# A change to a kernel

A Trainium2 kernel in raw Bass. Each change is traced through the code before it is run; then its result is given, and at the end why.

## The inputs

From the reference program:

~~~python
kernel_name = 'mk_gps_d1_gnn_r32_2ffeb4'
~~~

The reference program's inputs, by name, type and shape:

~~~text
x: float32 [512, 1024]
src: int32 [8192]
dst: int32 [8192]
L0_gnn_W_hh: float32 [2048, 1024]
L0_gnn_b_hh: float32 [1024]
L0_gnn_W_oo: float32 [2048, 1024]
L0_gnn_b_oo: float32 [1024]
L0_gnn_W_ho: float32 [2048, 1024]
L0_gnn_b_ho: float32 [1024]
L0_gnn_W_a: float32 [1024, 1]
L0_gnn_b_a: float32 [1]
L0_gnn_W_hn: float32 [2048, 1024]
L0_gnn_b_hn: float32 [1024]
L0_gnn_W_on: float32 [2048, 1024]
L0_gnn_b_on: float32 [1024]
L0_mix_w_qkv: float32 [1024, 3072]
L0_mix_b_qkv: float32 [3072]
L0_mix_w_proj: float32 [1024, 1024]
L0_mix_b_proj: float32 [1024]
L0_ffn_ln1_g: float32 [1024]
L0_ffn_ln1_b: float32 [1024]
L0_ffn_w1: float32 [128, 1024]
L0_ffn_b1: float32 [128]
L0_ffn_ln2_g: float32 [128]
L0_ffn_ln2_b: float32 [128]
L0_ffn_w2: float32 [1024, 128]
L0_ffn_b2: float32 [1024]
~~~

## The kernel

This version passes the check below. Parts that the changes do not touch are left out, as marked.

~~~python
import numpy as np
import concourse.bass as bass
from concourse import mybir
F32 = mybir.dt.float32
F32R = mybir.dt.float32r
BF16 = mybir.dt.bfloat16
FP16 = mybir.dt.float16
I32 = mybir.dt.int32
U32 = mybir.dt.uint32
ALU = mybir.AluOpType
ACT = mybir.ActivationFunctionType
AX = mybir.AxisListType
RMAX = bass.bass_isa.ReduceOp.max
RADD = bass.bass_isa.ReduceOp.add
P = 128
N = 512
D = 1024
H = 128
HEADS = 16
HD = D // HEADS
MT = N // P
KT = D // P
CW = 512
HALF = KT * CW // 2
E = 8192
ET = E // P
E_HH, E_OO = 256, 1280
T_HO = (E - E_HH - E_OO) // P
T_OO = E_OO // P
T_RAW = T_HO + T_OO
# ... lines 31 to 36 left out
LN_EPS = 1e-5
ROUND = 12582912.0
# ... lines 39 to 45 left out
BIASED = sorted(BIAS_ROW)
# ... lines 47 to 63 left out
T_EARLY = 36
SLOTS = 8
LAG = 2
SECOND = 2
LOADED = 4
# ... lines 69 to 76 stand in the diff
DEN8 = {(Q1, 0, 2): 0, (HN0, 1, 0): 1}
KV_AT = {(K1, 0, 0): 0, (Q0, 0, 0): 1}
def build(nc, x, src, dst, wt, bias_rows, bq, w_a, b_a, ln1_g, ln1_b, w1, b1, ln2_g, ln2_b, w2, b2, out):
    xn_d = nc.dram_tensor("xn_scratch", (MT, P, D), F32, kind="Internal").ap()
    table_d = nc.dram_tensor("edge_tables", (2 * 2 * N, D), F32, kind="Internal").ap()
    table_tiles = table_d.rearrange("(b m p) d -> b m p d", m=MT, p=P)
    top_d = nc.dram_tensor("node_top", (MT, P, D), F32, kind="Internal").ap()
    mix_d = nc.dram_tensor("mix_out", (MT, P, D), F32, kind="Internal").ap()
# ... lines 85 to 90 left out
    def sb(name, shape, dt, at=None):
        size = int(np.prod(shape[1:])) * mybir.dt.size(dt)
        return nc.alloc_sbuf_tensor_at(name, shape, dt, offset=region(size) if at is None else at)
# ... lines 94 to 103 left out
    w1_raw = sb("w1_raw", [P, D], F32, at_b)
    w2_raw = sb("w2_raw", [P, KT, H], F32, at_b + 4096)
    wq_tmp = sb("wq_tmp", [P, D], F32, at_b + 8192)
    feat_raw = sb("feat_raw", [P, 2, 2, D], F32, at_b)
    feat_dst_hi = sb("feat_dst_hi", [P, KT, E_HH], F32R, at_b)
    feat_dst_lo = sb("feat_dst_lo", [P, KT, E_HH], F32R, at_b + 8192)
    kbuf = sb("kbuf", [P, MT, CW], F32, at_b)
    vbuf = sb("vbuf", [P, MT, 4, P + 1], F32, at_b + 8192)
    qT1 = sb("qT1", [P, 4, N], F32, at_b)
    xn_raw = sb("xn_raw", [P, MT, D], F32, at_b)
    top = sb("top", [P, MT, D], F32, at_b)
    q8 = [sb(f"q8_{m}", [P, D], BF16, at_b + 4096 * m) for m in range(MT)]
    q8T = [sb(f"q8T_{m}", [P, KT, P], BF16, at_b + 4096 * m + 2048) for m in range(MT)]
    at_edge = region(4096 + 2048)
    wa_bc = sb("wa_bc", [P, D], F32, at_edge)
# ... lines 119 to 129 left out
    rows = sb("gathered_rows", [P, SLOTS, D], F32, at_big)
    dst_rows = sb("gathered_dst", [P, SECOND, D], F32, at_big + SLOTS * 4096)
# ... lines 132 to 138 left out
    x2 = sb("x2", [P, MT, D], F32, at_big)
    hbuf = sb("hbuf", [P, MT, D], F32, at_big + 16384)
# ... lines 141 to 162 left out
    g1_bc = sb("g1_bc", [P, D], F32, at_q)
    bb1_bc = sb("bb1_bc", [P, D], F32, at_q + 4096)
# ... lines 165 to 167 left out
    at_kv = region(8192)
    feat_src_lo = sb("feat_src_lo", [P, KT, E_HH], F32R, at_kv)
    tmp = sb("tmp", [P, 2, N], F32, at_kv)
    before16 = sb("before16", [P, P], FP16, at_kv)
    ones16 = sb("ones16", [P, P], FP16, at_kv + 256)
# ... lines 173 to 179 stand in the diff
    at_braw = region(2048)
    sel8 = sb("sel8", [P, 4, P], F32R, at_braw)
    q2 = [sb(f"q2_{m}", [P, H], BF16, at_braw + 512 * m) for m in range(MT)]
    q2T = [sb(f"q2T_{m}", [P, P], BF16, at_braw + 512 * m + 256) for m in range(MT)]
    at_bhl = region(4096)
    bias_bc = sb("bias_bc", [P, CW], F32, at_bhl)
# ... lines 186 to 189 left out
    iota = sb("iota", [P, N], FP16)
    ks8 = sb("ks8", [P, KT * 8], F32)
    rz = sb("rz", [P, N], F32, at_run + 2048)[64:72, :]
    z0 = sb("z0", [P, KT, P], F32, at_bhl)
# ... lines 194 to 196 left out
    zeros = sb("zeros", [P, P], FP16)
    w1T = sb("w1T", [P, KT, H], BF16)
    w2T = sb("w2T", [P, D], BF16)
    src_i = sb("src_i", [P, ET], I32)
    dst_i = sb("dst_i", [P, ET], I32)
    src_f = sb("src_f", [P, UT], F32)
    dst_f = sb("dst_f", [P, UT], F32)
    src_row = sb("src_row", [P, T_GATHERED], I32)
    dst_row = sb("dst_row", [P, T_GATHERED], I32)
    block_i = sb("block_i", [P, T_GATHERED], I32)
# ... lines 207 to 210 left out
    mx_e = sb("max_of_edge", [P, UT], F32)
    ex = sb("ex", [P, UT], F32)
    ex16 = sb("ex16", [P, UT], FP16)
    ex_hi = sb("ex_hi", [P, UT], F32)
    ex_lo = sb("ex_lo", [P, UT], F32)
# ... lines 216 to 222 stand in the diff
    wsum = sb("wsum", [P, 2], F32)
    wtot = sb("wtot", [P, 2], F32)
    wmean = sb("wmean", [P, 2], F32)
    wscale = sb("wscale", [P, 2], F32)
    wback = sb("wback", [P, 2], F32)
    mv2 = sb("mv2", [P, MT, 2], F32)
    bank_low = nc.alloc_psum_tensor("bank_low", [P, NB, CW], F32)
    bank_high = nc.alloc_psum_tensor("bank_high", [P, NB, CW], F32)
    bank = [t[:, i, :] for t in (bank_low, bank_high) for i in range(NB)]
    def sem(name):
        return nc.alloc_semaphore(name)
# ... lines 234 to 298 left out
    A_lo_done = sem("A_lo_done")
# ... lines 300 to 302 left out
    z0_done = sem("z0_done")
    bhn1_loaded = sem("bhn1_loaded")
    xnr_loaded = sem("xnr_loaded")
    xn_hi_done = sem("xn_hi_done")
    xn_lo_done = sem("xn_lo_done")
    x_part_loaded = sem("x_part_loaded")
# ... lines 309 to 318 stand in the diff
    y_psum = sem("y_psum")
    y_read = sem("y_read")
    gelu_done = sem("gelu_done")
    q2_ready = sem("q2_ready")
    q2T_psum = sem("q2T_psum")
# ... lines 324 to 331 left out
    xT, feat_src, feat_dst = ([[t[:, k, :] for k in range(KT)] for t in pair]
                              for pair in ((xT_hi, xT_lo), (feat_src_hi, feat_src_lo), (feat_dst_hi, feat_dst_lo)))
    oT = [[t[:, :] for t in half] for half in (oT_hi, oT_lo)]
    one_up = iota[:, 1:P + 1]
# ... lines 336 to 346 left out
    def use_of(kind, a, j):
        return USES.index((kind, a, j))
# ... lines 349 to 383 left out
    def _(sp):
        def load_x(m):
            sp.dma_start(x_in[:, m, :], x[m]).then_inc(x_loaded[m], 16)
        def load_half(c, h):
            sp.dma_start(raw[:, h, :], wt[WEIGHTS[c], :, h * HALF:(h + 1) * HALF]).then_inc(raw_loaded[h], 16)
        def load_bias(c):
            if c in BIASED:
                sp.wait_ge(seeded, seeds_to(c)) if seeds_to(c) else None
                sp.dma_start(bias_bc[:, :], bias_rows[BIAS_ROW[c], 0].partition_broadcast(P)).then_inc(bias_loaded, 16)
        def store(slot, dram, ready):
            sp.wait_ge(*ready)
            sp.dma_start(dram, stage[:, slot, :]).then_inc(stage_stored[slot], 16)
        def load_x_part(c):
            col = 0 if c == PR0 else CW
            if c == PR0:
                sp.wait_ge(oT_lo_done, KT)
            else:
                sp.wait_ge(x_added, MT)
            for m in range(MT):
                sp.dma_start(x_part[:, m, :], x[m, :, col:col + CW]).then_inc(x_part_loaded, 16)
# ... lines 404 to 409 left out
        sp.dma_start(w1_raw[:, :], w1).then_inc(w12_loaded, 16)
        sp.dma_start(w2_raw[:, :, :], w2).then_inc(w12_loaded, 16)
        for h in range(2):
            sp.wait_ge(w_lo_done, h + 1)
            load_half(1, h)
        for m in range(MT):
            sp.wait_ge(xn_ready, m + 1)
            sp.dma_start(xn_d[m], xn[:, m, :]).then_inc(xn_stored, 16)
        def load_next(c, h):
            sp.wait_ge(w_lo_done, 2 * (c - 1) + h + 1)
            load_half(c, h)
        for c in range(TABLES):
            load_next(c + 2, 0)
            load_bias(c + 1)
            for m in range(MT):
                store(m % 2, table_tiles[2 * (c // 4) + 1 - c % 4 // 2, m, :, (c % 2) * CW:(c % 2 + 1) * CW], was_read(c, m))
            load_next(c + 2, 1)
        for c in range(TABLES, BON0):
# ... lines 428 to 432 left out
            if c == HN1:
                sp.wait_ge(prod_ready, FIRST[HN1] + HEAD)
                for m in range(MT):
                    sp.dma_start(xn_raw[:, m, :], xn_d[m]).then_inc(xnr_loaded, 16)
            if c in STORED:
                dram = mix_d if c in (PR0, PR1) else top_d
                col = 0 if c in (HN0, ON0, PR0) else CW
                for i, m in enumerate(ROWS[c]):
                    store((stored_no(c) + i) % 2, dram[m, :, col:col + CW], was_read(c, i))
# ... lines 442 to 446 left out
        for s in range(2):
            sp.wait_ge(stage_stored[s], 16 * (stored_no(ON1 + 1) // 2))
        sp.wait_ge(xn_lo_done, KT)
        for m in range(MT):
            sp.dma_start(top[:, m, :], top_d[m]).then_inc(top_loaded, 16)
        for m in range(MT):
            sp.wait_ge(z_psum, m + 1)
            sp.dma_start(x2[:, m, :], mix_d[m]).then_inc(mix_loaded[m], 16)
# ... lines 455 to 461 stand in the diff
        for h in range(2):
            sp.wait_ge(prod_ready, FIRST[BON0] + 5 + HEAD)
            sp.dma_start(bhn1[:, h, :], wt[BHN1, :, h * HALF:(h + 1) * HALF]).then_inc(bhn1_loaded, 16)
        for j, m in enumerate(ORDER):
            sp.wait_ge(o_done, 2 * (j + 1))
            sp.dma_start(out[m], hbuf[:, m, :]).then_inc(out_stored, 16)
        sp.wait_ge(out_stored, 16 * MT)
    @block.gpsimd
    def _(pool):
        pool.memset(ident[:, :], 0.0).then_inc(pool_step, 1)
        pool.memset(ident16[:, :], 0.0).then_inc(pool_step, 1)
        pool.iota(iota[:, :], pattern=[[1, N]], base=0, channel_multiplier=0,
                  allow_small_or_imprecise_dtypes=True).then_inc(consts_ready, 1)
        pool.memset(nhalf[:, :], -0.5).then_inc(consts_ready, 1)
# ... lines 476 to 492 left out
        for m in range(MT):
            pool.wait_ge(rstd_asked, m + 1)
            pool.tensor_tensor(sm[:, 1, m:m + 1], sm[:, 0, m:m + 1], nhalf[:, 0:1], ALU.pow).then_inc(rstd_done, 1)
# ... lines 496 to 500 left out
        for side, index in enumerate((src_i, dst_i)):
            for u in range(2):
                pool.indirect_dma_start(
                    feat_raw[:, side, u, :], None, xn_d.rearrange("m p d -> (m p) d"),
                    bass.IndirectOffsetOnAxis(ap=index[:, T_RAW + u:T_RAW + u + 1].bitcast(U32), axis=0),
# ... lines 506 to 508 left out
        def gather(t, dest, index, landed, op=ALU.bypass):
            nodes = 2 * N if t < S_HO else 4 * N
            pool.indirect_dma_start(
                dest, None, table_d[0:nodes, :],
                bass.IndirectOffsetOnAxis(ap=index[:, t:t + 1].bitcast(U32), axis=0), compute_op=op,
            ).then_inc(landed, 16)
        pool.wait_ge(idx_ready, 5)
        for t in range(T_GATHERED + LAG):
# ... lines 517 to 519 left out
            if t < T_GATHERED:
# ... lines 521 to 524 left out
                if t in ADDED_HERE:
                    n = ADDED_HERE.index(t)
# ... lines 527 to 532 left out
                pool.wait_ge(src_landed[s], 16 * (u // SLOTS + 1))
                gather(u, rows[:, s, :], dst_row, dst_landed[s], ALU.add)
        pool.wait_ge(edge_max, UT)
        pool.wait_ge(att_psum, KT)
        pool.partition_all_reduce(m_bc[:, :], run[:, :], P, RMAX).then_inc(max_done, 1)
# ... lines 538 to 551 stand in the diff
        act.dma_start(src_i[:, :], src).then_inc(small_loaded, 16)
        act.dma_start(dst_i[:, :], dst).then_inc(small_loaded, 16)
        act.dma_start(bq_sb[:, :], bq).then_inc(small_loaded, 16)
        act.dma_start(ba_sb[:, :], b_a.partition_broadcast(P)).then_inc(small_loaded, 16)
        act.dma_start(wa_bc[:, :], w_a.partition_broadcast(P)).then_inc(small_loaded, 16)
        steps = [0]
        def step(ins):
            steps[0] += 1
            ins.then_inc(act_step, 1)
            act.wait_ge(act_step, steps[0])
        def hi_half(c, h):
# ... lines 563 to 569 left out
            act.activation(w_half(c, h)[0], raw[:, h, :], ACT.Copy).then_inc(w_hi_done, 1)
        def transposed_hi(m):
            for g in range(2):
                act.wait_ge(xT_psum, 2 * m + g + 1)
                act.activation(piece(xT_hi, m, g), piece_psum(m, g), ACT.Copy).then_inc(xT_hi_done, 1)
        act.wait_ge(raw_loaded[0], 16)
        act.activation(w_hi[:, 0, :], raw[:, 0, :], ACT.Copy).then_inc(w_hi_done, 1)
        transposed_hi(0)
        act.wait_ge(raw_loaded[1], 16)
        act.activation(w_hi[:, 1, :], raw[:, 1, :], ACT.Copy).then_inc(w_hi_done, 1)
        transposed_hi(1)
        transposed_hi(2)
        def evac_stage(n, slot, free, b):
# ... lines 583 to 585 left out
            act.activation(stage[:, slot, :], bank[b][:, :], ACT.Copy).then_inc(evac_done, 1)
        def seed(c, i):
            for nc_, ni in seeds.get((c, i), ()):
                act.wait_ge(bias_loaded, 16 * (BIASED.index(nc_) + 1))
                act.wait_ge(*was_read(*bank_free[nc_, ni]))
                act.activation(bank[bank_of[nc_, ni]][:, :], bias_bc[:, :], ACT.Copy).then_inc(seeded, 1)
# ... lines 592 to 601 left out
        def split_feat(side):
            dest = (feat_src_hi, feat_dst_hi)[side]
            act.wait_ge(feat_psum, side + 1)
            for b in range(4):
                act.activation(dest[:, 2 * b:2 * b + 2, :].rearrange("p k e -> p (k e)"), bank[4 + b][:, :], ACT.Copy).then_inc(feat_hi_done, 1)
# ... lines 607 to 609 left out
        def copy_mlp_weights():
            for n, (b, dest) in enumerate(((4, w1T[:, :, :].rearrange("p k h -> p (k h)")), (5, w2T[:, :]))):
                act.wait_ge(wqT_psum, n + 1)
                act.activation(dest, bank[b][:, :].bitcast(BF16), ACT.Copy).then_inc(wqT_done, 1)
        def positive_part(c, i, use, dest, **by):
# ... lines 615 to 620 left out
            act.activation(dest, ps, ACT.Relu, bias=by.get("pos", 0.0)).then_inc(evac_done, 1)
            act.activation(t, t, ACT.Exp, scale=-1.0).then_inc(kq_exp_done, 1)
        def copy_kv(a):
            act.wait_ge(kv_psum, a + 1)
            act.wait_ge(kv_cleared, 1)
            for b in range(2):
                pv = bank[6 + b][:, :].rearrange("p (j e) -> p j e", j=2)
                for g in range(2):
                    r = slice(64 * g, 64 * g + 64)
                    act.activation(kvb[r, 4 * a + 2 * b:4 * a + 2 * b + 2, r], pv[r, :, r], ACT.Copy).then_inc(kvb_done, 1)
        def attend(a, j):
# ... lines 632 to 634 left out
            act.activation(tmp[:, u % 2, :], bank[6 + j % 2][:, :], ACT.Copy).then_inc(zb_copied, 1)
            act.wait_ge(tmp_used, u + 1)
            act.activation(oT_hi[4 * a + j][:, :], qT[a][:, j, :], ACT.Copy).then_inc(oT_hi_done, 1)
        act.wait_ge(dve_consts, 2)
        for c in range(TABLES, BON0):
# ... lines 640 to 657 left out
            for i, m in enumerate(ROWS[c]):
# ... lines 659 to 661 left out
                elif c in (V0, V1):
                    act.wait_ge(prod_ready, n + 1 + HEAD)
                    act.activation(vbuf[:, m, :, 0:P], bank[bank_of[c, i]][:, :].rearrange("p (j e) -> p j e", j=4), ACT.Copy).then_inc(evac_done, 1)
# ... lines 665 to 674 left out
            if c == ON0:
                act.wait_ge(xnr_loaded, 16 * MT)
                act.wait_ge(edge_dot, T_GATHERED)
                for k in range(KT):
                    act.activation(xn_hi[k][:, :, :], xn_raw[:, :, k * P:(k + 1) * P], ACT.Copy).then_inc(xn_hi_done, 1)
# ... lines 680 to 685 left out
        hi_half(BON1, 0)
        hi_half(BON1, 1)
        act.wait_ge(A_psum, 1)
        for b in range(NB):
            act.activation(A_raw[:, b, :], bank[4 + b][:, :], ACT.Copy, accum_out=den[:, b:b + 1]).then_inc(A_copied, 1)
# ... lines 691 to 696 stand in the diff
            act.activation(z0[:, k, :], bank[4 + k % 4][:, 0:P], ACT.Copy).then_inc(z0_done, 1)
        def copy_qT(j):
            act.wait_ge(qT_psum, j + 1)
            act.activation(q8T[ORDER[j]][:, :, :].rearrange("p k h -> p (k h)"), bank[4][:, :].bitcast(BF16), ACT.Copy).then_inc(qT_done, 1)
        def gelu(j):
            y = y1[ORDER[j]][:, :]
            act.wait_ge(y_read, j + 1)
            act.activation(y, y, ACT.Gelu).then_inc(gelu_done, 1)
# ... lines 705 to 716 stand in the diff
        copy_q2T(2)
        gelu(3)
        copy_q2T(3)
    @block.vector
    def _(dve):
        steps = [0]
        asked = [0]
        def step(ins):
            steps[0] += 1
            ins.then_inc(dve_step, 1)
            dve.wait_ge(dve_step, steps[0])
        def ask(ins):
            asked[0] += 1
            ins.then_inc(rstd_asked, 1)
            return asked[0]
        dve.memset(f32(sel8[64:128, :, :]), 0.0)
        dve.memset(ones16[:, :], 1.0)
        dve.memset(first_tile[:, 0, 0:1], 0.0)
        dve.memset(first_tile[:, 0, 1:2], float(S_HO))
        dve.memset(seg_ends[:, 0:1], 0.0)
        dve.memset(zeros[:, :], 0.0).then_inc(dve_consts, 1)
# ... lines 738 to 743 stand in the diff
            v, y, a, r = (sm[:, i, m:m + 1] for i in range(4))
            step(dve.tensor_tensor(a, y, y, ALU.mult))
            step(dve.tensor_tensor(a, a, v, ALU.mult))
            step(dve.tensor_scalar(a, a, -0.5, 1.5, ALU.mult, ALU.add))
            step(dve.tensor_tensor(r, y, a, ALU.mult))
            dve.tensor_scalar(xn[:, m, :], x_in[:, m, :], mv[:, m, 0:1], r, ALU.subtract, ALU.mult).then_inc(xn_ready, 1)
        def statistics(m):
# ... lines 751 to 753 left out
            step(dve.bn_aggr(mv[:, m, :], stats[:, m, :, :]))
            ask(dve.tensor_scalar(sm[:, 0, m:m + 1], mv[:, m, 1:2], LN_EPS, None, ALU.add))
        def lo_half(c, h):
            hi, lo = w_half(c, h)
            dve.wait_ge(w_hi_done, 2 * c + h + 1)
            dve.tensor_tensor(lo, raw[:, h, :], f32(hi), ALU.subtract).then_inc(w_lo_done, 1)
        def lo_first(h):
            dve.wait_ge(w_hi_done, h + 1)
            dve.tensor_tensor(w_lo[:, h, :], raw[:, h, :], f32(w_hi[:, h, :]), ALU.subtract).then_inc(w_lo_done, 1)
        def transposed_lo(m):
            for g in range(2):
                dve.wait_ge(xT_hi_done, 2 * m + g + 1)
                dve.tensor_tensor(piece(xT_lo, m, g), piece_psum(m, g), f32(piece(xT_hi, m, g)), ALU.subtract).then_inc(xT_lo_done, 1)
        def count_segments():
# ... lines 768 to 770 left out
            for b in range(1, NB):
                last = dve.tensor_scalar(above[:, b - 1, :], dst_raw[:, :], float(b * P), None, ALU.is_ge)
            step(last)
            dve.tensor_scalar(in_block[:, 0, :], above[:, 0, 0:T_RAW], -1.0, 1.0, ALU.mult, ALU.add)
            for b in range(1, NB - 1):
                dve.tensor_tensor(in_block[:, b, :], above[:, b - 1, 0:T_RAW], above[:, b, 0:T_RAW], ALU.subtract)
# ... lines 777 to 780 left out
            for k, last in enumerate((T_HO - 1, T_RAW - 1)):
                ins = dve.tensor_copy(ends[:, :, k], counted[:, :, last])
            step(ins)
            dve.tensor_tensor(seg_rows[:, :], seg_ends[:, 1:2 * NB + 1], seg_ends[:, 0:2 * NB], ALU.subtract).then_inc(seg_ready, 1)
        def place_edges():
# ... lines 786 to 794 left out
            for b in range(NB):
                for k, cols in enumerate((slice(0, T_HO), slice(T_HO, T_RAW))):
                    last = dve.scalar_tensor_tensor(out=placed[:, b, cols], in0=counted[:, b, cols], scalar=seg_offset[:, 2 * b + k:2 * b + k + 1],
# ... lines 798 to 810 left out
        def place_rows(t, n):
            cols = slice(t, t + n)
            first, w, values = (0, S_HO, ho_values[:, cols]) if t < T_HO else (S_HO, S_OO, oo_values[:, t - T_HO:t - T_HO + n])
            same = same_tile[:, 0:n, 0:w]
            dve.tensor_tensor(hot_place[:, cols, :], along(one_up, n, P), spread(place_no[:, cols], n, P), ALU.is_equal).then_inc(place_ready, 1)
            step(dve.tensor_tensor(same, along(iota[:, first:first + w], n, w), spread(tile_no[:, cols], n, w), ALU.is_equal))
            dve.tensor_tensor(values[:, :, 0, :], same, spread(src_raw[:, cols], n, w), ALU.mult).then_inc(place_ready, 1)
            dve.tensor_tensor(values[:, :, 1, :], same, spread(dst_1[:, cols], n, w), ALU.mult).then_inc(place_ready, 1)
            dve.wait_ge(place_ready, 3 * (t // PLACE + 1))
        def read_places():
            for k, (first, w) in enumerate(((0, S_HO), (S_HO, S_OO))):
                for b in range(1, NB):
                    edge = first_tile[:, b, k:k + 1]
                    if b == 1:
                        ins = dve.tensor_scalar(block_f[:, first:first + w], iota[:, first:first + w], edge, None, ALU.is_ge)
                    else:
                        ins = dve.scalar_tensor_tensor(out=block_f[:, first:first + w], in0=iota[:, first:first + w], scalar=edge,
# ... lines 828 to 831 left out
            for k, (first, w) in enumerate(((0, S_HO), (S_HO, S_OO))):
                cols, at = slice(first, first + w), 2 * first
                dve.tensor_copy(src_f[:, cols], bank[6][:, at:at + w])
                dve.tensor_scalar(src_row[:, cols], bank[6][:, at:at + w], float(2 * k * N), None, ALU.add).then_inc(idx_ready, 1)
                step(dve.tensor_scalar(dst_sorted[:, cols], bank[6][:, at + w:at + 2 * w], 1.0, None, ALU.mult))
                dve.tensor_scalar(dst_row[:, cols], dst_sorted[:, cols], 1.0, float((2 * k + 1) * N - 1), ALU.max, ALU.add).then_inc(idx_ready, 1)
            dve.scalar_tensor_tensor(out=dst_f[:, 0:T_GATHERED], in0=block_f[:, :], scalar=-float(P), in1=dst_sorted[:, :],
                                     op0=ALU.mult, op1=ALU.add).then_inc(idx_ready, 1)
# ... lines 840 to 856 left out
        dve.tensor_scalar(nbq[:, :], bq_sb[:, :], -1.0, None, ALU.mult).then_inc(dve_consts, 1)
# ... lines 858 to 879 left out
        for n, (w, dest) in enumerate(((w1_raw[:, :], w1T[:, :, :].rearrange("p k h -> p (k h)")), (w2_flat, w2T[:, :]))):
            step(dve.tensor_scalar(wq_tmp[:, :], w, wscale[:, n:n + 1], ROUND, ALU.mult, ALU.add))
            step(dve.tensor_scalar(wq_tmp[:, :], wq_tmp[:, :], ROUND + 1.0, ROUND - 1.0, ALU.min, ALU.max))
            ins = dve.tensor_scalar(dest, wq_tmp[:, :], ROUND, None, ALU.subtract)
            ins.then_inc(wq_done, 1)
# ... lines 885 to 889 left out
        def load_blocks(t):
            cols = block_i[0:1, t:t + LOADED]
# ... lines 892 to 917 left out
        def mask_others(t):
            w, nodes = (P, one_up) if t < T_GATHERED else (N, iota[:, :])
            dve.tensor_scalar(other[:, t % 2, 0:w], nodes, dst_f[:, t:t + 1], NEG, ALU.not_equal, ALU.mult).then_inc(edge_mask, 1)
# ... lines 921 to 938 left out
        def split_feat(side):
            dest, hi = ((feat_src_lo, feat_src_hi), (feat_dst_lo, feat_dst_hi))[side]
            for b in range(4):
                dve.wait_ge(feat_hi_done, 4 * side + b + 1)
                two = (slice(None), slice(2 * b, 2 * b + 2), slice(None))
                dve.tensor_tensor(dest[two].rearrange("p k e -> p (k e)"), bank[4 + b][:, :],
                                  f32(hi[two]).rearrange("p k e -> p (k e)"), ALU.subtract).then_inc(feat_lo_done, 1)
# ... lines 946 to 981 left out
        def attend(a, j):
            u = use_of("z", a, j)
            dve.wait_ge(zb_copied, 4 * a + j + 1)
            dve.tensor_tensor(qT[a][:, j, :], bank[4 + j % 2][:, :], tmp[:, u % 2, :], ALU.mult).then_inc(tmp_used, 1)
            dve.wait_ge(oT_hi_done, 4 * a + j + 1)
            dve.tensor_tensor(oT_lo[4 * a + j][:, :], qT[a][:, j, :], f32(oT_hi[4 * a + j][:, :]), ALU.subtract).then_inc(oT_lo_done, 1)
        def invert_den(a):
# ... lines 989 to 994 left out
            dve.tensor_tensor(rz_hl[96:104, :], rz, f32(rz_hl[64:72, :]), ALU.subtract).then_inc(rz_done, 1)
# ... lines 996 to 1001 left out
        def take_maximum(t, thrown_away):
# ... lines 1003 to 1009 left out
            dve.scalar_tensor_tensor(out=thrown_away[:, 0:w], in0=nodes, scalar=dst_f[:, t:t + 1], in1=best,
                                     op0=ALU.is_equal, op1=ALU.mult, accum_out=mx_e[:, t:t + 1]).then_inc(mx_gathered, 1)
# ... lines 1012 to 1017 left out
        for c in range(TABLES, ON1 + 1):
# ... lines 1019 to 1058 left out
            if c == ON0:
                for k in range(KT):
                    dve.wait_ge(xn_hi_done, k + 1)
                    dve.tensor_tensor(xn_lo[k][:, :, :], xn_raw[:, :, k * P:(k + 1) * P], f32(xn_hi[k][:, :, :]), ALU.subtract).then_inc(xn_lo_done, 1)
        lo_half(BON0, 1)
        def exponents(a, b):
            cols = slice(a, b)
            dve.wait_ge(mx_gathered, b + 2)
            step(dve.tensor_scalar(mx_e[:, cols], mx_e[:, cols], ba_sb[:, 0:1], None, ALU.add))
            step(dve.scalar_tensor_tensor(out=ex[:, cols], in0=logit[:, cols], scalar=ba_sb[:, 0:1], in1=mx_e[:, cols], op0=ALU.add, op1=ALU.subtract))
            dve.tensor_scalar(ex[:, cols], ex[:, cols], 0.0, None, ALU.min).then_inc(ex_asked, 1)
            dve.wait_ge(ex_done, 1 if a == 0 else 2)
            step(dve.tensor_copy(ex16[:, cols], ex[:, cols]))
            step(dve.tensor_copy(ex_hi[:, cols], ex16[:, cols]))
            step(dve.tensor_tensor(ex_lo[:, cols], ex[:, cols], ex_hi[:, cols], ALU.subtract))
        def hot_rows(t, s):
            if t >= 2:
                dve.wait_ge(hot_used, t - 1)
            w, nodes = (P, one_up) if t < T_GATHERED else (N, iota[:, :])
            dve.tensor_scalar(hot_src[:, s, :], iota[:, :], src_f[:, t:t + 1], None, ALU.is_equal).then_inc(hot_done, 1)
            dve.tensor_scalar(hot_hi[:, s, 0:w], nodes, dst_f[:, t:t + 1], ex_hi[:, t:t + 1], ALU.is_equal, ALU.mult).then_inc(hot_done, 1)
            dve.tensor_scalar(hot_lo[:, s, 0:w], nodes, dst_f[:, t:t + 1], ex_lo[:, t:t + 1], ALU.is_equal, ALU.mult).then_inc(hot_done, 1)
# ... lines 1081 to 1090 left out
        for h in range(2):
            dve.wait_ge(w_hi_done, 2 * BON1 + h + 1)
            hi, lo = w_half(BON1, h)
            for part in range(2):
                cols = slice(part * HALF // 2, (part + 1) * HALF // 2)
                ins = dve.tensor_tensor(lo[:, cols], raw[:, h, cols], f32(hi[:, cols]), ALU.subtract)
                if part:
                    ins.then_inc(w_lo_done, 1)
# ... lines 1099 to 1101 left out
        for b in range(NB):
# ... lines 1103 to 1105 left out
            dve.tensor_scalar(A_raw[:, b, :], A_raw[:, b, :], rden[:, b:b + 1], None, ALU.mult).then_inc(A_scaled, 1)
        for s in range(MT):
            dve.wait_ge(A_hi_done, s + 1)
            dve.tensor_tensor(AT_lo[:, s, :], bank[s][:, :], f32(AT_hi[:, s, :]), ALU.subtract).then_inc(A_lo_done, 1)
        for k in range(KT):
# ... lines 1111 to 1128 stand in the diff
            return sm[:, i, m:m + 1]
        def rstd_wait(n):
            dve.wait_ge(rstd_done, n)
        def quantise(h, amax_col, scale_col, back_col, m, which, dest):
# ... lines 1133 to 1138 stand in the diff
            return dve.tensor_scalar(dest, h, ROUND + 127.0, ROUND, ALU.min, ALU.subtract)
        def asked_no(m, which):
            return MT + POWERS.index((m, which)) + 1
# ... lines 1142 to 1164 stand in the diff
            dve.scalar_tensor_tensor(out=y1[m][:, :], in0=bank[5][:, 0:H], scalar=small(6, m), in1=b1_bc[:, :], op0=ALU.mult,
                                     op1=ALU.add).then_inc(y_read, 1)
        def norm_hidden(j):
            m = ORDER[j]
            y, yn = y1[m][:, :], y2[m][:, :]
# ... lines 1170 to 1172 left out
            ask(dve.tensor_scalar(small(8, m), mv2[:, m, 1:2], LN_EPS, None, ALU.add))
            step(dve.scalar_tensor_tensor(out=yn, in0=y, scalar=mv2[:, m, 0:1], in1=g2_bc[:, :], op0=ALU.subtract, op1=ALU.mult))
        def quantise_hidden(j):
            m = ORDER[j]
            yn = y2[m][:, :]
            rstd_wait(asked_no(m, "r3"))
            step(dve.scalar_tensor_tensor(out=yn, in0=yn, scalar=small(9, m), in1=bb2_bc[:, :], op0=ALU.mult, op1=ALU.add))
# ... lines 1180 to 1186 stand in the diff
                dve.scalar_tensor_tensor(out=hbuf[:, m, col], in0=bank[7 if c == 0 else 3][:, :], scalar=small(12, m),
# ... lines 1188 to 1222 stand in the diff
        pe.sem_inc(prod_ready, HEAD)
        pe.wait_ge(consts_ready, 6)
        pe.wait_ge(dve_consts, 1)
        def transpose_rows(m):
            pe.wait_ge(xn_ready, m + 1)
            if m >= 2:
                pe.wait_ge(xT_lo_done, 2 * (m - 1))
            for k in range(KT):
                ins = pe.transpose(piece_psum(m, k // 4)[:, k % 4, :], xn[:, m, k * P:(k + 1) * P], ident[:, :])
                if k % 4 == 3:
                    ins.then_inc(xT_psum, 1)
        def split_product(dest, pairs, start, stop):
            last = None
            for i, (lh, ll, rh, rl) in enumerate(pairs):
                last_one = stop and i == len(pairs) - 1
                pe.matmul(dest, lh, rh, start=start and i == 0, stop=False, skip_group_check=True)
                pe.matmul(dest, lh, rl, start=False, stop=False, skip_group_check=True)
                last = pe.matmul(dest, ll, rh, start=False, stop=last_one, skip_group_check=True)
            return last
        def half_product(b, c, h, m, lhs, start, stop, each_k=None):
            hi, lo = w_half(c, h)
            for k in range(4 * h, 4 * h + 4):
                if each_k:
                    each_k(k)
                cols = slice((k % 4) * CW, (k % 4 + 1) * CW)
                pair = (lhs[0][k][:, m * P:(m + 1) * P], lhs[1][k][:, m * P:(m + 1) * P], hi[:, cols], lo[:, cols])
                last = split_product(bank[b][:, :], [pair], start and k % 4 == 0, stop and k % 4 == 3)
            return last
        def half_product_q(b, c, h, i):
            hi, lo = w_half(c, h)
            pairs = []
            for k in range(4 * h, 4 * h + 4):
                cols = slice((k % 4) * CW + i * P, (k % 4) * CW + (i + 1) * P)
                pairs.append((hi[:, cols], lo[:, cols], xT_hi[:, k, :], xT_lo[:, k, :]))
            return split_product(bank[b][:, :], pairs, h == 0, h == 1)
        def first_chunk():
            for m in range(MT):
                pe.wait_ge(evac_done, m + 1)
                for h in range(2):
                    last = half_product(m, 0, h, m, xT, h == 0, h == 1, lambda k: wait_first(m, k))
                    if m == MT - 1 and h == 0:
                        last.then_inc(first_halves, 1)
                last.then_inc(prod_ready, 1)
        def chunk_product(c, lhs, before=None):
            for h in range(2):
                pe.wait_ge(w_lo_done, 2 * c + h + 1)
                for i, m in enumerate(ROWS[c]):
# ... lines 1270 to 1272 left out
                    if c in (Q0, Q1):
                        last = half_product_q(b, c, h, i)
                    else:
                        last = half_product(b, c, h, m, lhs, h == 0 and c not in BIASED and c not in (HHB0, HHB1),
                                            h == 1 and c not in (HHT0, HHT1), before if i == 0 else None)
                    if h:
                        last.then_inc(prod_ready, 1)
                    elif i == len(ROWS[c]) - 1:
                        last.then_inc(first_halves, 1)
# ... lines 1282 to 1287 left out
        def transpose_feat(side):
# ... lines 1289 to 1293 left out
            for k in range(KT):
                for u in range(2):
                    ins = pe.transpose(bank[4 + k // 2][:, (k % 2) * E_HH + u * P:(k % 2) * E_HH + (u + 1) * P],
                                       feat_raw[:, side, u, k * P:(k + 1) * P], ident[:, :])
            ins.then_inc(feat_psum, 1)
# ... lines 1299 to 1311 left out
        def sort_edges():
            pe.wait_ge(place_ready, 3 * (T_HO // PLACE + 1))
            for t in range(T_RAW):
                values = ho_values[:, t] if t < T_HO else oo_values[:, t - T_HO]
                out = bank[6][:, 0:2 * S_HO] if t < T_HO else bank[6][:, 2 * S_HO:2 * T_GATHERED]
                last = pe.matmul(out, hot_place[:, t, :], values.rearrange("p v t -> p (v t)"), start=t in (0, T_HO), stop=t in (T_HO - 1, T_RAW - 1))
            last.then_inc(place_psum, 1)
# ... lines 1319 to 1328 left out
        def transpose_mlp_weights():
            pe.wait_ge(feat_lo_done, 8)
            pe.wait_ge(wq_done, 2)
            for k in range(KT):
                last = pe.transpose(bank[4][:, :].bitcast(BF16)[:, k * P:(k + 1) * P], w1T[:, k, :], ident16[:, :])
            last.then_inc(wqT_psum, 1)
            for k in range(KT):
                last = pe.transpose(bank[5][:, :].bitcast(BF16)[:, k * P:(k + 1) * P], w2T[:, k * H:(k + 1) * H], ident16[:, :])
            last.then_inc(wqT_psum, 1)
        def kv_product(a):
# ... lines 1339 to 1344 left out
            for j in range(4):
                cols = slice(j * P, (j + 1) * P)
                for m in range(MT):
                    last = pe.matmul(bank[6 + j // 2][:, (j % 2) * 256:(j % 2) * 256 + P + 1], kbuf[:, m, cols], vbuf[:, m, j, :],
                                     start=m == 0, stop=m == MT - 1)
            last.then_inc(kv_psum, 1)
        def den8(a):
# ... lines 1352 to 1356 left out
            for j in range(4):
                pair = 4 * a + j
                last = pe.matmul(bank[7][0:8, :], ks8[:, 8 * pair:8 * pair + 8], qT[a][:, j, :], start=j == 0, stop=j == 3)
            last.then_inc(den8_psum, 1)
# ... lines 1361 to 1383 left out
        for c in range(TABLES, BON0):
# ... lines 1385 to 1388 left out
            lhs = {PR0: oT, PR1: oT, HHT0: feat_src, HHT1: feat_src, HHB0: feat_dst, HHB1: feat_dst}.get(c, xT)
# ... lines 1390 to 1393 left out
        for s in range(MT):
            pe.matmul(bank[4 + s][:, :], zeros[:, :], iota[:, :], start=True, stop=True)
        for t in range(T_GATHERED):
            if t % LOADED == 0:
                cols = block_i[0:1, t:t + LOADED]
                _, block_of = nc.values_load_multi_w_load_instructions(cols, engines=[mybir.EngineType.PE], min_val=0, max_val=NB - 1)
            out = bank_high[:, bass.ds(block_of[t % LOADED], 1), :].rearrange("p b n -> p (b n)")
            pe.wait_ge(hot_done, 3 * (t + 1))
            pe.matmul(out, hot_hi[:, t % 2, 0:P], hot_src[:, t % 2, :], start=False, stop=True, skip_group_check=True)
            pe.matmul(out, hot_lo[:, t % 2, 0:P], hot_src[:, t % 2, :], start=False, stop=True, skip_group_check=True).then_inc(hot_used, 1)
        for t in range(T_GATHERED, UT):
            pe.wait_ge(hot_done, 3 * (t + 1))
            for b in range(NB):
                pe.matmul(bank[4 + b], hot_hi[:, t % 2, b * P:(b + 1) * P], hot_src[:, t % 2, :], start=False, stop=True, skip_group_check=True)
                last = pe.matmul(bank[4 + b], hot_lo[:, t % 2, b * P:(b + 1) * P], hot_src[:, t % 2, :], start=False, stop=True, skip_group_check=True)
            last.then_inc(hot_used, 1)
        pe.matmul(bank[7][:, :], zeros[:, :], iota[:, :], start=False, stop=True, skip_group_check=True).then_inc(A_psum, 1)
        pe.wait_ge(evac_done, evac_no(ON1, 2) + HEAD)
        pe.wait_ge(evac_done, evac_no(HN1, 0) + HEAD)
        for b in range(NB):
            pe.wait_ge(A_scaled, b + 1)
            for s in range(MT):
                last = pe.transpose(bank[s][:, b * P:(b + 1) * P], A_raw[:, b, s * P:(s + 1) * P], ident[:, :])
                if b == NB - 1:
                    last.then_inc(AT_psum, 1)
        pe.wait_ge(A_lo_done, MT)
        for k in range(KT):
            if k >= 4:
                pe.wait_ge(z_lo_done, k - 3)
                pe.wait_ge(z0_done, k - 3)
            pe.wait_ge(xn_lo_done, k + 1)
            pairs = [(xn_hi[k][:, s, :], xn_lo[k][:, s, :], AT_hi[:, s, :], AT_lo[:, s, :]) for s in range(MT)]
            split_product(bank[4 + k % 4][:, :], pairs, True, True).then_inc(z_psum, 1)
        def up(j):
            m = ORDER[j]
            pe.wait_ge(q_ready, j + 1)
# ... lines 1430 to 1434 left out
            for k in range(KT):
                last = pe.transpose(bank[4][:, :].bitcast(BF16)[:, k * P:(k + 1) * P], q8[m][:, k * P:(k + 1) * P], ident16[:, :])
            last.then_inc(qT_psum, 1)
# ... lines 1438 to 1440 left out
            for k in range(KT):
                last = pe.matmul(bank[5][:, 0:H], q8T[m][:, k, :], w1T[:, k, :], start=k == 0, stop=k == KT - 1)
            last.then_inc(y_psum, 1)
        def down(j):
            m = ORDER[j]
# ... lines 1446 to 1448 left out
            pe.transpose(bank[6][:, 0:P // 2].bitcast(BF16), q2[m][:, :], ident16[:, :]).then_inc(q2T_psum, 1)
            pe.wait_ge(q2T_done, j + 1)
            for c in range(2):
                if j >= 1:
                    pe.wait_ge(o_done, 2 * j + c - 1)
# ... lines 1454 to 1461 stand in the diff
                        if c == 0:
                            pe.wait_ge(z0_done, KT)
                            pe.wait_ge(raw_loaded[k // 4], 16 * (BHN0 + 1))
# ... lines 1465 to 1477 stand in the diff
        bottom(0, 1)
        bottom(1, 0)
        bottom(1, 1)
        up(0)
# ... lines 1482 to 1493 left out
def kernel(**inputs):
# ... lines 1495 to 1498 left out
    def chunk(w, col):
        return w[:, col:col + CW].reshape(KT, P, CW).transpose(1, 0, 2).reshape(P, KT * CW)
    def halves(w):
        return [w[0:D], w[D:2 * D]]
    chunks = []
    for kind in ("ho", "oo"):
        for w in halves(arr(f"L0_gnn_W_{kind}")):
            chunks += [chunk(w, 0), chunk(w, CW)]
    qkv = arr("L0_mix_w_qkv")
    wq, wk, wv = qkv[:, 0:D], qkv[:, D:2 * D], qkv[:, 2 * D:3 * D]
    hn, on, pr = halves(arr("L0_gnn_W_hn")), halves(arr("L0_gnn_W_on")), arr("L0_mix_w_proj")
    hh = halves(arr("L0_gnn_W_hh"))
    chunks += [chunk(hh[0], 0), chunk(hh[1], 0), chunk(hh[0], CW), chunk(hh[1], CW),
               chunk(wk, 0), chunk(hn[0], 0), chunk(wv, 0), chunk(hn[0], CW), chunk(wk, CW), chunk(wv, CW), chunk(wq, 0), chunk(wq, CW),
               chunk(on[0], 0), chunk(on[0], CW), chunk(pr, 0), chunk(pr, CW),
               chunk(on[1], 0), chunk(on[1], CW), chunk(hn[1], 0), chunk(hn[1], CW)]
    bqkv = arr("L0_mix_b_qkv")
    b_hn, b_on, b_pr = arr("L0_gnn_b_hn"), arr("L0_gnn_b_on"), arr("L0_mix_b_proj")
    bk, bv = bqkv[D:2 * D], bqkv[2 * D:3 * D]
# ... lines 1518 to 1552 left out
~~~

## The check

Each version is built for the chip and then run in the instruction-level simulator with its race detector on. The run must end, and the outputs must be finite and agree with the reference within bounds. A version can fail by a data race, a semaphore race, a deadlock, NaN or inf, wrong values, a read of memory that it has not written, or a refusal by the build. The simulator fills memory that was never written with NaN and refuses most reads of bytes that still belong to an earlier tile.

## Change 1, to the kernel above

~~~diff
--- before.py
+++ after.py
@@ -69,8 +69,7 @@
 ADDED_HERE = [t for t in range(T_GATHERED) if t % 2]
 HEAD = 4
 ORDER = [1, 2, 3, 0]
-POWERS = [(ORDER[j], r) for j, r in ((0, "r1"), (0, "r2"), (1, "r1"), (1, "r2"), (0, "r3"), (2, "r1"), (2, "r2"), (1, "r3"),
-                                     (3, "r1"), (3, "r2"), (2, "r3"), (3, "r3"))]
+POWERS = [(ORDER[j], r) for j, r in ((0, "r1"), (1, "r1"), (0, "r3"), (2, "r1"), (1, "r3"), (3, "r1"), (2, "r3"), (3, "r3"))]
 USES = [("k", a, j) for a in range(2) for j in range(4)] + [("q", 0, j) for j in range(4)] + [("z", 0, j) for j in range(4)] + \
        [("q", 1, j) for j in range(4)] + [("z", 1, j) for j in range(4)]
 ATTEND = {(Q1, 1, 0): [(0, 0), (0, 1)], (Q1, 1, 1): [(0, 2), (0, 3)], (PR0, 0, 1): [(1, 0), (1, 1)], (PR0, 0, 2): [(1, 2), (1, 3)]}
@@ -173,7 +172,6 @@
     x_part = sb("x_part", [P, MT, CW], F32, at_kv)
     kvb = sb("kvb", [P, KT, P], F32, at_kv + 4096)
     AT_lo = sb("AT_lo", [P, MT, N], F32R, at_kv)
-    b2_bc = sb("b2_bc", [P, D], F32, at_kv)
     b1_bc = sb("b1_bc", [P, H], F32, at_kv + 4096)
     g2_bc = sb("g2_bc", [P, H], F32, at_kv + 4608)
     bb2_bc = sb("bb2_bc", [P, H], F32, at_kv + 5120)
@@ -216,7 +214,9 @@
     bq_sb = sb("bq_sb", [P, KT], F32)
     nbq = sb("nbq", [P, KT], F32)
     ba_sb = sb("ba_sb", [P, 1], F32)
-    nhalf = sb("nhalf", [P, MT], F32)
+    nhalf = sb("nhalf", [P, 1], F32)
+    round_up = sb("round_up", [P, 1], F32)
+    row_0 = sb("row_0", [P, 1], I32)
     stats = sb("stats", [P, MT, 2, 6], F32)
     mv = sb("mv", [P, MT, 2], F32)
     sm = sb("small", [P, 16, MT], F32)
@@ -309,10 +309,13 @@
     x_added = sem("x_added")
     mix_loaded = [sem(f"mix_loaded{m}") for m in range(MT)]
     top_loaded = sem("top_loaded")
+    top_seeded = sem("top_seeded")
     bc_loaded = sem("bc_loaded")
     bot_evac = sem("bot_evac")
     x2_done = sem("x2_done")
     xb_done = sem("xb_done")
+    scale_ready = sem("scale_ready")
+    scaled = sem("scaled")
     q_ready = sem("q_ready")
     qT_psum = sem("qT_psum")
     qT_done = sem("qT_done")
@@ -455,7 +458,6 @@
         sp.wait_ge(z_psum, KT)
         sp.dma_start(g1_bc[:, :], ln1_g.partition_broadcast(P)).then_inc(bc_loaded, 16)
         sp.dma_start(bb1_bc[:, :], ln1_b.partition_broadcast(P)).then_inc(bc_loaded, 16)
-        sp.dma_start(b2_bc[:, :], b2.partition_broadcast(P)).then_inc(bc_loaded, 16)
         sp.dma_start(b1_bc[:, :], b1.partition_broadcast(P)).then_inc(bc_loaded, 16)
         sp.dma_start(g2_bc[:, :], ln2_g.partition_broadcast(P)).then_inc(bc_loaded, 16)
         sp.dma_start(bb2_bc[:, :], ln2_b.partition_broadcast(P)).then_inc(bc_loaded, 16)
@@ -538,14 +540,16 @@
         def power(n):
             pool.wait_ge(rstd_asked, n + MT + 1)
             m, which = POWERS[n]
-            src_c, dst_c = {"r1": (0, 1), "r2": (2, 3), "r3": (8, 9)}[which]
+            src_c, dst_c = {"r1": (0, 3), "r3": (8, 9)}[which]
             pool.tensor_tensor(sm[:, dst_c, m:m + 1], sm[:, src_c, m:m + 1], nhalf[:, 0:1], ALU.pow).then_inc(rstd_done, 1)
         for n, (m, which) in enumerate(POWERS):
             power(n)
-            if which == "r2":
-                pool.wait_ge(bc_loaded, 16 * 6)
+            if which == "r1":
                 pool.wait_ge(x2_done, ORDER.index(m) + 1)
-                pool.tensor_tensor(x2[:, m, :], x2[:, m, :], b2_bc[:, :], ALU.add).then_inc(xb_done, 1)
+                pool.indirect_dma_start(
+                    x2[:, m, :], None, b2.rearrange("(o d) -> o d", o=1),
+                    bass.IndirectOffsetOnAxis(ap=row_0[:, 0:1].bitcast(U32), axis=0), compute_op=ALU.add,
+                ).then_inc(xb_done, 16)
     @block.scalar
     def _(act):
         act.sem_inc(evac_done, HEAD)
@@ -691,6 +695,20 @@
         for s in range(MT):
             act.wait_ge(AT_psum, s + 1)
             act.activation(AT_hi[:, s, :], bank[s][:, :], ACT.Copy).then_inc(A_hi_done, 1)
+        def seed_top(q):
+            m, col = ORDER[q // 2], q % 2 * CW
+            if q == 0:
+                act.wait_ge(top_loaded, 16 * MT)
+                act.wait_ge(A_lo_done, MT)
+            if q >= 3:
+                act.wait_ge(bot_evac, q - 2)
+            act.activation(bank[q % 3][:, :], top[:, m, col:col + CW], ACT.Copy).then_inc(top_seeded, 1)
+        def scale_rows(j):
+            act.wait_ge(scale_ready, j + 1)
+            h = hbuf[:, ORDER[j], :]
+            act.activation(h, h, ACT.Identity, scale=sm[:, 5, ORDER[j]:ORDER[j] + 1], bias=round_up[:, 0:1]).then_inc(scaled, 1)
+        for q in range(3):
+            seed_top(q)
         for k in range(KT):
             act.wait_ge(z_psum, k + 1)
             act.activation(xT_hi[:, k, :], bank[4 + k % 4][:, :], ACT.Copy).then_inc(z_hi_done, 1)
@@ -705,12 +723,21 @@
         def copy_q2T(j):
             act.wait_ge(q2T_psum, j + 1)
             act.activation(q2T[ORDER[j]][:, :], bank[6][:, 0:P // 2].bitcast(BF16), ACT.Copy).then_inc(q2T_done, 1)
+        seed_top(3)
+        seed_top(4)
+        scale_rows(0)
         copy_qT(0)
+        seed_top(5)
+        seed_top(6)
         gelu(0)
+        scale_rows(1)
         copy_qT(1)
         copy_q2T(0)
+        seed_top(7)
         gelu(1)
+        scale_rows(2)
         copy_qT(2)
+        scale_rows(3)
         gelu(2)
         copy_qT(3)
         copy_q2T(1)
@@ -738,6 +765,8 @@
         dve.memset(run[:, :], NEG).then_inc(dve_step, 1)
         dve.memset(ks8[:, :], 0.0)
         dve.memset(f32(rz_hl[64:128, :]), 0.0)
+        dve.memset(round_up[:, :], ROUND)
+        dve.memset(row_0[:, :], 0)
         steps[0] += 1
         def normalise(m):
             dve.wait_ge(rstd_done, m + 1)
@@ -1111,18 +1140,16 @@
             dve.wait_ge(z_hi_done, k + 1)
             dve.wait_ge(z0_done, k + 1)
             dve.tensor_tensor(xT_lo[:, k, :], bank[4 + k % 4][:, :], f32(xT_hi[:, k, :]), ALU.subtract).then_inc(z_lo_done, 1)
-        dve.wait_ge(top_loaded, 16 * MT)
         def finish_rows(j):
             m = ORDER[j]
             for c in range(2):
                 q = 2 * j + c
                 cols = slice(c * CW, (c + 1) * CW)
                 dve.wait_ge(prod_ready, FIRST[BON0] + q + 1 + HEAD)
-                dve.tensor_tensor(top[:, m, cols], bank[q % 3][:, :], top[:, m, cols], ALU.add).then_inc(bot_evac, 1)
                 dve.wait_ge(mix_loaded[m], 16)
+                dve.scalar_tensor_tensor(out=x2[:, m, cols], in0=bank[q % 3][:, :], scalar=0.0, in1=x2[:, m, cols],
+                                         op0=ALU.max, op1=ALU.add).then_inc(bot_evac, 1)
                 dve.wait_ge(bot_evac, q + 1)
-                step(dve.scalar_tensor_tensor(out=x2[:, m, cols], in0=top[:, m, cols], scalar=0.0, in1=x2[:, m, cols],
-                                              op0=ALU.max, op1=ALU.add))
                 ins = dve.bn_stats(stats[:, m, c, :], x2[:, m, cols])
             step(ins)
         def small(i, m):
@@ -1133,6 +1160,10 @@
             step(dve.tensor_reduce(small(amax_col, m), h, AX.X, ALU.max, apply_absolute_value=True))
             step(dve.tensor_scalar(small(amax_col, m), small(amax_col, m), 1e-5, None, ALU.max))
             step(dve.reciprocal(small(scale_col, m), small(amax_col, m)))
+            if which == 0:
+                dve.tensor_scalar(small(scale_col, m), small(scale_col, m), 127.0, None, ALU.mult).then_inc(scale_ready, 1)
+                dve.tensor_scalar(small(back_col, m), small(amax_col, m), wback[:, which:which + 1], None, ALU.mult)
+                return None
             step(dve.tensor_scalar(small(scale_col, m), small(scale_col, m), 127.0, None, ALU.mult))
             dve.tensor_scalar(small(back_col, m), small(amax_col, m), wback[:, which:which + 1], None, ALU.mult)
             step(dve.tensor_scalar(h, h, small(scale_col, m), ROUND, ALU.mult, ALU.add))
@@ -1142,23 +1173,21 @@
         def norm_in(j):
             m = ORDER[j]
             step(dve.bn_aggr(mv[:, m, :], stats[:, m, :, :]))
-            ask(dve.tensor_scalar(small(0, m), mv[:, m, 1:2], LN_EPS, None, ALU.add))
-            dve.wait_ge(bc_loaded, 16 * 6)
+            ask(dve.tensor_scalar(small(0, m), mv[:, m, 1:2], 1.0 + LN_EPS, LN_EPS * LN_EPS, ALU.mult, ALU.add))
+            dve.wait_ge(bc_loaded, 16 * 5)
             dve.scalar_tensor_tensor(out=hbuf[:, m, :], in0=x2[:, m, :], scalar=mv[:, m, 0:1], in1=g1_bc[:, :],
                                      op0=ALU.subtract, op1=ALU.mult).then_inc(x2_done, 1)
-        def norm_again(j):
-            m = ORDER[j]
-            rstd_wait(asked_no(m, "r1"))
-            step(dve.tensor_tensor(small(2, m), small(1, m), small(1, m), ALU.mult))
-            ask(dve.tensor_scalar(small(2, m), small(2, m), mv[:, m, 1:2], LN_EPS, ALU.mult, ALU.add))
         def quantise_in(j):
             m = ORDER[j]
             h = hbuf[:, m, :]
-            rstd_wait(asked_no(m, "r2"))
-            step(dve.tensor_tensor(small(3, m), small(3, m), small(1, m), ALU.mult))
+            rstd_wait(asked_no(m, "r1"))
             dve.wait_ge(x2_done, j + 1)
             step(dve.scalar_tensor_tensor(out=h, in0=h, scalar=small(3, m), in1=bb1_bc[:, :], op0=ALU.mult, op1=ALU.add))
-            quantise(h, 4, 5, 6, m, 0, q8[m][:, :]).then_inc(q_ready, 1)
+            quantise(h, 4, 5, 6, m, 0, None)
+        def round_in(j):
+            m = ORDER[j]
+            dve.wait_ge(scaled, j + 1)
+            dve.tensor_scalar(q8[m][:, :], hbuf[:, m, :], ROUND + 127.0, ROUND, ALU.min, ALU.subtract).then_inc(q_ready, 1)
         def hidden(j):
             m = ORDER[j]
             dve.wait_ge(y_psum, j + 1)
@@ -1180,7 +1209,7 @@
             quantise(yn, 10, 11, 12, m, 1, q2[m][:, :]).then_inc(q2_ready, 1)
         def mlp_out(j):
             m = ORDER[j]
-            dve.wait_ge(xb_done, j + 1)
+            dve.wait_ge(xb_done, 16 * (j + 1))
             for c in range(2):
                 col = slice(c * CW, (c + 1) * CW)
                 dve.wait_ge(o_psum, 2 * j + c + 1)
@@ -1188,35 +1217,35 @@
                                          in1=x2[:, m, col], op0=ALU.mult, op1=ALU.add).then_inc(o_done, 1)
         finish_rows(0)
         norm_in(0)
-        norm_again(0)
         quantise_in(0)
         finish_rows(1)
+        round_in(0)
         norm_in(1)
+        quantise_in(1)
         hidden(0)
-        norm_again(1)
         norm_hidden(0)
-        quantise_in(1)
+        round_in(1)
+        finish_rows(2)
         quantise_hidden(0)
-        finish_rows(2)
         norm_in(2)
         hidden(1)
-        norm_again(2)
-        mlp_out(0)
         norm_hidden(1)
         quantise_in(2)
+        mlp_out(0)
         finish_rows(3)
+        round_in(2)
         norm_in(3)
-        norm_again(3)
         quantise_hidden(1)
         quantise_in(3)
         hidden(2)
         norm_hidden(2)
+        round_in(3)
         quantise_hidden(2)
+        mlp_out(1)
         hidden(3)
         norm_hidden(3)
-        mlp_out(1)
+        mlp_out(2)
         quantise_hidden(3)
-        mlp_out(2)
         mlp_out(3)
     @block.tensor
     def _(pe):
@@ -1454,8 +1483,7 @@
                 pe.matmul(bank[7 if c == 0 else 3][:, :], q2T[m][:, :], w2T[:, c * CW:(c + 1) * CW], start=True, stop=True).then_inc(o_psum, 1)
         def bottom(j, c):
             q = 2 * j + c
-            if q >= 3:
-                pe.wait_ge(bot_evac, q - 2)
+            pe.wait_ge(top_seeded, q + 1)
             if ORDER[j] == 0:
                 for k in range(KT):
                     if k % 4 == 0:
@@ -1465,13 +1493,13 @@
                         else:
                             pe.wait_ge(bhn1_loaded, 32)
                     w = (raw, bhn1)[c][:, k // 4, (k % 4) * CW:(k % 4 + 1) * CW]
-                    last = pe.matmul(bank[q % 3][:, :], z0[:, k, :], w, start=k == 0, stop=k == KT - 1)
+                    last = pe.matmul(bank[q % 3][:, :], z0[:, k, :], w, start=False, stop=k == KT - 1, skip_group_check=True)
                 last.then_inc(prod_ready, 1)
                 return
             chunk = (BON0, BON1)[c]
             pe.wait_ge(w_lo_done, 2 * (chunk + 1))
             for h in range(2):
-                last = half_product(q % 3, chunk, h, ORDER[j], xT, h == 0, h == 1,
+                last = half_product(q % 3, chunk, h, ORDER[j], xT, False, h == 1,
                                     (lambda k: pe.wait_ge(z_lo_done, k + 1)) if q == 0 else None)
             last.then_inc(prod_ready, 1)
         bottom(0, 0)
~~~

### Trace

1. Hunks in order.
- POWERS: 12 entries become 8, with "r2" gone.
- b2_bc is dropped from at_kv.
- nhalf shrinks to [P, 1]. round_up [P, 1] F32 and row_0 [P, 1] I32 are added.
- Semaphores top_seeded, scale_ready and scaled are added.
- SP: the b2 load is dropped, so bc_loaded ends at 80.
- Pool: "r1" now goes column 0 to 3. The b2 add becomes an accumulating indirect DMA into x2[:, m, :], with xb_done +16.
- ACT: seed_top writes top into banks 0 to 2; scale_rows works in place on hbuf.
- DVE: two memsets are added, finish_rows reads PSUM directly, quantise splits, round_in is added, norm_again is removed, mlp_out waits for 16 * (j + 1), and the calls are reordered.
- PE: bottom waits for top_seeded and uses start=False.

2. Does the single power compute the old double norm? Formerly r1 = (v+e)^-0.5 and r2 = (v·r1²+e)^-0.5. The product is (v + e·v + e²)^-0.5. The new operand is `1.0 + LN_EPS, LN_EPS * LN_EPS, ALU.mult, ALU.add`, the same quantity; its power is written to small(3) and read there by quantise_in. The values agree.

3. Does POWERS match the asks? The DVE asks in norm_in(0), norm_in(1), norm_hidden(0), norm_in(2), norm_hidden(1), norm_in(3), norm_hidden(2), norm_hidden(3). POWERS reads 0r1, 1r1, 0r3, 2r1, 1r3, 3r1, 2r3, 3r3. All eight line up, and nhalf is read only at column 0.

4. Are the new constants written before use? round_up and row_0 are memset near the start of the DVE stream. scale_rows is reached through scale_ready, and the Pool DMA through x2_done, both incremented by DVE instructions far behind them with many completed waits between. No other printed name covers those bytes. The ACT affine takes pointer scale and bias, which the engine allows.

5. Do the seeds and ACT order deadlock? seed_top(0..2) need top_loaded 64 and A_lo_done 4, neither of which needs a later ACT instruction in the printed lines. The first four z products need no evacuation.
- seed_top(3), seed_top(4) need bot_evac 1, 2, from finish_rows(0), on q=0 and 1.
- DVE then does quantise_in(0) and finish_rows(1), q=2 and 3, both seeded. round_in(0) needs scaled 1, which ACT issues before copy_qT(0).
- seed_top(5), seed_top(6) need bot_evac 3 and 4, both given by finish_rows(1). finish_rows(2) reads q=4 and 5, seeded by then.
- seed_top(7) needs bot_evac 5, from finish_rows(2). copy_q2T(0), ahead of it, needs quantise_hidden(0), which follows finish_rows(2). finish_rows(3) comes later on DVE.
- scale_rows(3) needs quantise_in(3), behind round_in(2), which needs scaled 3 from the earlier scale_rows(2).
The PE's later up/down order is left out, but no cycle shows in ACT against DVE.

6. Does q8 overwrite unread top? q8_m and q8T_m lie in the 4096 bytes of top[:, m, :]. round_in(0) writes m=1 after scaled 1, behind seeds 0 and 1 on ACT. round_in(1), m=2, follows seeds 2 and 3. round_in(2), m=3, follows seeds 4 and 5. round_in(3), m=0, follows seeds 6 and 7. All are covered by `dve.wait_ge(scaled, j + 1)`.

7. Are PSUM accesses to banks 0 to 2 ordered? Seed 0 waits for A_lo_done MT, so the DVE reads of banks 0 to 3 are over, and ACT's own AT_hi copies precede it. For q=3, bank 0 waits for bot_evac 1. The PE waits for top_seeded q+1. No collision appears.

8. Do the written bits allow a nonzero seed? The PSUM page of the Trainium skill says ACT writes leave the bits alone, and a matmul without first_mm adds only where the bit is set. The last PE writes to banks 0, 1, 2 before seeding are `pe.transpose(bank[s][:, b * P:(b + 1) * P], ...)`, b = 0..3. If each transpose carries the start flag, as packed transposes do in that page's account, b=3 clears the whole bank and sets only columns 384 to 511. Then bottom(0, 0), with start=False, overwrites columns 0 to 383 on its first matmul and the top term is lost there. The same holds for q=1 and 2. From q=3 the bits are full, since q=0's matmuls covered all 512 columns. The transpose's flag is not printed, so this is strongly suspected: wrong x2 for node tiles 1 and half of 2, visible at the output comparison.

9. Is the indirect DMA sound as an access? Its index is 0 on every partition, the source is one row of D, and the destination is [P, D] fp32; a repeated source is allowed, and Pool's queue is the one that may accumulate. x2[:, m, :] is complete and already read by the normalising instruction when x2_done reaches j+1. The data side is ordered at issue.

10. What does xb_done count now? Previously each +1 came from a Pool compute instruction. Now four DMAs each give +16 to one semaphore: `.then_inc(xb_done, 16)`, waited as `dve.wait_ge(xb_done, 16 * (j + 1))`. By hand:
- DMA 0 (m=1) is issued after power(0) and x2_done 1.
- DMA 1 (m=2) is issued after power(1) and x2_done 2, from norm_in(1).
- Pool has no wait on xb_done between them, so both can be in flight.
- DVE reaches mlp_out(0), wait 16, only after norm_in(1), norm_in(2) and quantise_in(2). By then DMA 1 may be issued, and DMA 2 also, since power(2) and power(3) depend only on norm_hidden(0) and norm_in(2).
So value 16 can be met by increments of DMA 1 or 2 while DMA 0 has not landed.

11. Could queue order rescue it? The DMA page of the Trainium skill says two DMAs on one queue are not ordered in completion, that several in flight sharing a semaphore can fill each other's count, and that each in-flight slot needs its own. Nothing printed between DMA 0's issue and DMA 1's issue waits for DMA 0. mlp_out(1), wait 32, has the same trouble with DMAs 2 and 3. Only the last wait, 64, is unambiguous. The wait for 16 therefore is met by different increments, and x2[:, 1, :] may be read while it is being accumulated.

12. Weighing. The shared xb_done follows from printed lines alone and is met at mlp_out(0), during the run. The lost seed of step 8 rests on the unprinted transpose flag and would show only when outputs are compared. The semaphore race is ranked first, wrong values second. The forecast is a semaphore race on xb_done.

Verdict before the run: it fails with a semaphore race (chance of passing: 17 in 100).

### Result

The version failed with a semaphore race.

~~~text
SemaphoreRace: DVE (I-5674) waits for semaphore $204 xb_done >= 16, which can be met by Pool (I-1115) (incremented it to 16) and also by Pool (I-1129) (incremented it to 48): on hardware the wait may pass after either.
~~~

## Trying a fix

Steps 10 and 11 found this fault. DVE (I-5674) is the wait in mlp_out(0) on xb_done >= 16, which Pool's I-1115 or I-1129 can meet. A repair can use one semaphore per row tile, as mix_loaded has, so that no other DMA fills the count. No second printed wait takes a partial count of accumulating DMAs.

~~~diff
--- before.py
+++ after.py
@@ -314,5 +314,5 @@
     bot_evac = sem("bot_evac")
     x2_done = sem("x2_done")
-    xb_done = sem("xb_done")
+    xb_done = [sem(f"xb_done{m}") for m in range(MT)]
     scale_ready = sem("scale_ready")
     scaled = sem("scaled")
@@ -550,5 +550,5 @@
                     x2[:, m, :], None, b2.rearrange("(o d) -> o d", o=1),
                     bass.IndirectOffsetOnAxis(ap=row_0[:, 0:1].bitcast(U32), axis=0), compute_op=ALU.add,
-                ).then_inc(xb_done, 16)
+                ).then_inc(xb_done[m], 16)
     @block.scalar
     def _(act):
@@ -1210,5 +1210,5 @@
         def mlp_out(j):
             m = ORDER[j]
-            dve.wait_ge(xb_done, 16 * (j + 1))
+            dve.wait_ge(xb_done[m], 16)
             for c in range(2):
                 col = slice(c * CW, (c + 1) * CW)
~~~

Each tile's semaphore now receives one DMA's 16 increments, and mlp_out waits for the full 16 of its own tile, so no other DMA can meet the wait. Three more semaphores are used; the message's number 204 suggests room below 256. The main risk is the fault of step 8: if each transpose clears its bank's written bits, the seeds of banks 0 to 2 are partly overwritten and the outputs are wrong. That keeps the chance near even. Chance of passing: 50 in 100.

The patched version gave wrong values.

~~~text
output 0 (512, 1024): relative error 2.077e-01 (under 2e-2 is asked for); farthest at (220, 770): 2.1436853408813477 for 5.2823615074157715
~~~

### A second try, on top of the first

The semaphore race is gone and a fault that it hid shows, the one step 8 suspected: the farthest element, row 220, lies in node tile 1, the tile of q=0 and q=1. The last PE writes to banks 0 to 2 before the seeds are the transposes of A_raw, b = 0 to 3. Likely each clears its bank's written bits, so after b=3 only columns 384 to 511 are marked. ACT's seed sets no bit. The first matmul of `bottom`, made start=False by the change, then overwrites `top` in columns 0 to 383 for q = 0, 1, 2; later seeds find full bits. A repair can mark all 512 columns after the DVE's last read and before the seeds. A zero matmul does so, as the kernel does for banks 4 to 7, with a semaphore that seed_top(0) waits for.

~~~diff
--- before.py
+++ after.py
@@ -311,4 +311,5 @@
     top_loaded = sem("top_loaded")
     top_seeded = sem("top_seeded")
+    bits_set = sem("bits_set")
     bc_loaded = sem("bc_loaded")
     bot_evac = sem("bot_evac")
@@ -701,4 +702,5 @@
                 act.wait_ge(top_loaded, 16 * MT)
                 act.wait_ge(A_lo_done, MT)
+                act.wait_ge(bits_set, 3)
             if q >= 3:
                 act.wait_ge(bot_evac, q - 2)
@@ -1447,4 +1449,6 @@
                     last.then_inc(AT_psum, 1)
         pe.wait_ge(A_lo_done, MT)
+        for s in range(3):
+            pe.matmul(bank[s][:, :], zeros[:, :], iota[:, :], start=True, stop=True).then_inc(bits_set, 1)
         for k in range(KT):
             if k >= 4:
~~~

After A_lo_done reaches 4, banks 0 to 2 are free, and the zero matmuls mark every column of all four quadrants. The seeds follow bits_set 3, so the products add onto `top`. PE waits here for nothing that ACT's seeds supply, so no deadlock is added. `zeros` and `iota` have their own space. One more semaphore is used. What remains is a second source of wrong values, perhaps in the accumulating DMA, behind this one. Chance of passing: 87 in 100.

The patched version passed the check.

The second run confirms both repairs together; it was not run on a chip. The first run had already ended without the race. The patch cures both faults and keeps the change, at the price of seeds 0 to 2 waiting for three extra PE matmuls. The retained `act.wait_ge(A_lo_done, MT)` is now redundant behind `bits_set`. The first try's search for a second wait passes over mlp_out(1) and mlp_out(2), at 32 and 48, but its patch mends them on the same line.

## Why change 1 failed

The rule of the race is in the Trainium skill's DMA page: completions of several DMAs in flight may fill one count, so a wait for part of their total does not show which of them has landed. Where a wait counts DMAs, an increment that it does not count is safe only when ordered after the wait or after the increments that it counts; DMAs 1 and 2 had neither order. Before the change each increment belonged to a Pool compute instruction, raised in queue order when that instruction completed.

The second fault falls under the PSUM page's rule: ACT writes leave the written bits alone, and a matmul without the start flag adds only where a bit is set. Before the change the groups in `bottom` began with `start=True` and DVE added `top` afterwards, so old bits did not matter.

A chip would be exposed too: by the DMA page, 16 can be reached by parts of several DMAs, so `mlp_out(0)` may read `x2[:, 1, :]` without `b2` on some partitions (not run).

The trace in hindsight. The forecast was right. Step 10 decided it, and step 11 supplied the rule. The result settles the wait at 16; the waits at 32 and 48 were not reported.

Step 8 named the second fault and step 12 ranked it behind the first, as the runs bore out: with the race mended alone the values were wrong, and once the bits of banks 0 to 2 were set they agreed. The transpose's flag itself stays unprinted. Step 5 left the later PE order open; the run after the first try reached its outputs, so that order does not deadlock, and the patched version ends too.

To carry over. When Pool compute is replaced by DMAs that keep one counting semaphore, list for each wait the DMAs that it does not count. Each must be ordered after the wait, or after the DMAs that it counts have completed; where one is not, give the DMAs their own semaphores, add that order, or wait for the total of all of them. When a matmul group switches to `start=False` over a nonzero ACT or DVE seed, check that earlier PE writes set the bits on every column that the group writes and that no later start flag cleared them.
